# A change to a kernel

A Trainium2 kernel in raw Bass. Each change is traced through the code before it is run; then its result is given, and at the end why.

## The inputs

From the reference program:

~~~python
kernel_name = 'mk_gnn_ffn_d2_gnn_r8_821e35'
~~~

The reference program's inputs, by name, type and shape:

~~~text
x: float32 [6250, 256]
src: int32 [106250]
dst: int32 [106250]
edge_attr_64: float32 [106250, 64]
L0_gnn_W: float32 [256, 256]
L0_gnn_att_src: float32 [4, 64]
L0_gnn_att_dst: float32 [4, 64]
L0_gnn_bias: float32 [256]
L0_ffn_router_w1: float32 [256, 128]
L0_ffn_router_b1: float32 [128]
L0_ffn_router_w2: float32 [128, 6]
L0_ffn_router_b2: float32 [6]
L0_ffn_expert_w1: float32 [6, 256, 256]
L0_ffn_expert_b1: float32 [6, 256]
L0_ffn_expert_w2: float32 [6, 256, 256]
L0_ffn_expert_b2: float32 [6, 256]
L0_ffn_expert_w3: float32 [6, 256, 256]
L0_ffn_expert_b3: float32 [6, 256]
L1_gnn_W1: float32 [256, 320]
L1_gnn_W2: float32 [256, 256]
L1_gnn_att_l: float32 [1, 256]
L1_gnn_att_r: float32 [1, 256]
L1_gnn_bias: float32 [256]
L1_ffn_Wr: float32 [256, 8]
L1_ffn_br: float32 [8]
L1_ffn_W1: float32 [8, 256, 256]
L1_ffn_b1: float32 [8, 256]
L1_ffn_g1: float32 [8, 256]
L1_ffn_be1: float32 [8, 256]
L1_ffn_m1: float32 [8, 256]
L1_ffn_v1: float32 [8, 256]
L1_ffn_W2: float32 [8, 256, 256]
L1_ffn_b2: float32 [8, 256]
L1_ffn_g2: float32 [8, 256]
L1_ffn_be2: float32 [8, 256]
L1_ffn_m2: float32 [8, 256]
L1_ffn_v2: float32 [8, 256]
L1_ffn_Wo: float32 [8, 256, 256]
L1_ffn_bo: float32 [8, 256]
~~~

## The kernel

This version passes the check below. Parts that the changes do not touch are left out, as marked.

~~~python
from contextlib import ExitStack
import numpy as np
import concourse.bass as bass
from concourse import mybir
F32 = mybir.dt.float32
I32 = mybir.dt.int32
BF16 = mybir.dt.bfloat16
ALU = mybir.AluOpType
ACT = mybir.ActivationFunctionType
AX = mybir.AxisListType
P = 128
N = 6250
D = 256
TN = 125
NT = N // TN
E = 106250
EP = 125
EC = E // EP
C = 2
UE = P * C
UNITS = (E + (UE - 1) * NT) // UE
U = 8
SU = (UNITS + U - 1) // U
Q = U * C
CP = 4
V = Q // CP
# ... lines 27 to 32 stand in the diff
CUTS = (slice(0, 112), slice(112, 125))
ND = len(CUTS) * 16
MR = 6
BODIES = (SU + LAG) // RING
GT = 2
GN = GT * TN
NG = NT // GT
# ... lines 40 to 42 left out
assert UE == 1 << LOG_UE and (SU + LAG) % RING == 0 and RING * V % MR == 0 and SU * U <= KU * P and (NG + 1) % 2 == 0 and EP * EC == E
HEADS = (4, 1)
# ... lines 45 to 48 left out
XTILES = (2 * N + EXPERTS[0] * (XT - 1)) // XT
HI = XTILES * XT // P
assert HI <= P and (XTILES + 3 - 4 - 5) % 4 == 0 and NT % 4 == 2
def build(nc, a, out):
    ctx = ExitStack()
    with ctx:
        def sb(name, shape, dt=F32, scope=ctx):
            return scope.enter_context(nc.sbuf_tensor(name, shape, dt))
        sems = {}
        stage = [0]
        def S(name):
            if name not in sems:
                sems[name] = nc.alloc_semaphore(name=f"{name}_{stage[0]}")
            return sems[name]
# ... lines 63 to 67 left out
        def after(eng, name, count):
            if not isinstance(count, int) or count > 0:
                eng.wait_ge(S(name), count)
        def held(eng, name):
            eng.sem_inc(S(name), 1)
        def copy(out_, in_):
            return nc.vector.tensor_scalar(out_, in_, 1.0, None, ALU.mult)
        bank = [ctx.enter_context(nc.psum_tensor(f"bank{k}", [P, 512], F32)) for k in range(8)]
        pack_d = nc.dram_tensor("edge_pack", [EPAD, 2], I32).ap()
        dst_d = nc.dram_tensor("edge_dst", [2, EPAD], BF16).ap()
        ubase_d = nc.dram_tensor("unit_base", [KU * P], F32).ap()
        q_d = nc.dram_tensor("edge_q", [EPAD], F32).ap()
        unit_d = nc.dram_tensor("unit_table", [KU * P, 2], I32).ap()
# ... lines 81 to 83 left out
        X = sb("X", [TN, NT, D])
        ident = sb("ident", [P, P])
        iota_b = sb("iota_b", [P, P], BF16)
        nid = sb("nid", [P, NT])
        ones = sb("ones", [P, P])
        unit_i = sb("unit_i", [1, KU * P], I32)
        ubase = sb("ubase", [P, KU * P])
        unit_j = sb("unit_j", [1, KU * P], I32)
        unode = sb("unode", [P, KU * P])
# ... lines 93 to 96 left out
        fresh = sb("fresh", [P, KU * P])
        ue_bc = sb("ue_bc", [EP, AE])
# ... lines 99 to 106 left out
        def grouped(i, lag):
            return not isinstance(i, int) or lag <= i < NG + lag
        def late(i, k):
            return not isinstance(i, int) or i >= k
        def xtile(t):
            return X[:, bass.ds(t, 1), :].rearrange("p o d -> p (o d)")
        def rows(l, acc, pos_i, share, sc):
            H = HEADS[l]
            DH = D // H
            W = DH + 1
            HW = H * W
# ... lines 118 to 120 left out
            wraw = sb(p + "wraw", [P, 2, D + AE], F32, sc)
            xn = sb(p + "xn", [TN, 2, GT, D], F32, sc)
# ... lines 123 to 125 left out
            sd = sb(p + "sd", [TN, 4, GT], F32, sc)
            rs = sb(p + "rs", [TN, 4, GT], F32, sc)
            bias = sb(p + "bias", [TN, D], F32, sc)
            if l == 0:
                att = sb(p + "att", [P, 2, D], F32, sc)
# ... lines 131 to 137 stand in the diff
                lo_i = sb("lo_i", [EP, EC], I32, sc)
                hl = sb("hl", [EP, 2, EC], BF16, sc)
                base = sb("base", [P, NT], F32, sc)
# ... lines 141 to 148 stand in the diff
                int_u = sb("int_u", [P, KU], I32, sc)
                uf = sb("uf", [P, KU], F32, sc)
                tile_f = sb("tile_f", [P, NT], F32, sc)
                int_tile = sb("int_tile", [P, NT], I32, sc)
                bound = sb("bound", [P, NT], F32, sc)
                zeros = sb("zeros", [P, NT], F32, sc)
                ptr = sb("ptr", [P, NT + 1], F32, sc)
                width = sb("width", [P, NT], F32, sc)
                width_i = sb("width_i", [P, NT], I32, sc)
                nunit_i = sb("nunit_i", [P, NT], I32, sc)
                nunit = sb("nunit", [P, NT], F32, sc)
                ends = sb("ends", [P, NT], F32, sc)
                starts = sb("starts", [P, NT], F32, sc)
                off = sb("off", [P, NT], F32, sc)
                ge = sb("ge", [P, KU, NT], F32, sc)
                jf = sb("jf", [P, KU], F32, sc)
                hot = sb("hot", [P, KU, NT], F32, sc)
                sf = sb("sf", [P, KU], F32, sc)
                sf2 = sb("sf2", [P, KU], F32, sc)
                unit_t = sb("unit_t", [P, KU, 2], I32, sc)
                w1a = sb("w1a", [P, 2, AE], F32, sc)
                attl = sb("attl", [P, 2, 1], F32, sc)
                attl_b = sb("attl_b", [P, 2, EP], F32, sc)
            else:
# ... lines 173 to 175 left out
                T = sb(p + "T", [TN, 2, GT, W], F32, sc)
                yg = sb(p + "yg", [TN, 4, GT, 2, D], F32, sc)
            def run(eng, slot):
                paced(eng, slot, NG + 2, 4, 4, 3)
            with nc.Block() as block:
                @block.sync
                def _(sp):
                    def load_x(i, r):
                        for c in CUTS:
                            sp.dma_start(X[c, bass.ds(i * GT, GT), :], a["x"][bass.ds(i * GN, GN), :].rearrange("(u p) d -> p u d", p=TN)[c]).then_inc(S(p + f"x_in{r}"), 16)
                    if l == 0:
                        for c in CUTS:
                            sp.dma_start(dst_t[c, :], a["dst"].rearrange("(p c) -> p c", p=EP)[c]).then_inc(S("dst_in"), 16)
                        for i in range(4):
                            load_x(i, i)
                        for c in CUTS:
                            sp.dma_start(src_t[c, :], a["src"].rearrange("(p c) -> p c", p=EP)[c]).then_inc(S("src_in"), 16)
# ... lines 193 to 197 left out
                    sp.dma_start(bias[:, :], a[f"L{l}_gnn_bias"].rearrange("(o d) -> o d", o=1).broadcast_to([TN, D])).then_inc(S(p + "bias"), 16)
                    if l == 0:
                        sp.wait_ge(S("pads_set"), 1)
                        sp.dma_start(pack_d[E:EPAD, :].rearrange("(p c) k -> p c k", p=P), pad_pack[:, :, :]).then_inc(S("pad_out"), 16)
                        sp.dma_start(dst_d[:, E:EPAD].rearrange("k (p c) -> p k c", p=P), pad_hl[:, :, :]).then_inc(S("pad_out"), 16)
                        for k in (0, 1):
                            sp.dma_start(rows_d[k][N:N + 1, :], pad_row[:, 0:HEADS[k] * (D // HEADS[k] + 1)]).then_inc(S("pad_out"), 16)
                        sp.dma_start(q_d[E:EPAD].rearrange("(p c) -> p c", p=P), pad_q[:, :]).then_inc(S("pad_out"), 16)
                    def slot(i, r, t):
                        if l == 0 and (not isinstance(i, int) or i + 4 < NG):
                            sp.wait_ge(S(p + f"x_in{r}"), t * ND + ND)
                            held(sp, p + "x_seen")
                            load_x(i + 4, r)
                        if grouped(i, 2):
                            sp.wait_ge(S(p + "evac"), i - 1)
                            held(sp, p + "evac_seen")
                            from_ = acc[:, bass.ds((i - 2) * GT * HW, GT * HW)].rearrange("p (u w) -> p u w", u=GT) if l == 0 else T[:, r % 2, :, :]
                            for c in CUTS:
                                sp.dma_start(rows_d[l][bass.ds((i - 2) * GN, GN), :].rearrange("(u p) w -> p u w", p=TN)[c], from_[c]).then_inc(S(p + f"row_out{r % 2}"), 16)
# ... lines 217 to 222 stand in the diff
                        sp.wait_ge(S("pack_made"), 1)
# ... lines 224 to 238 stand in the diff
                    else:
                        run(sp, slot)
                    sp.wait_ge(S(p + "row_out0"), ND * ((NG + 1) // 2))
                    sp.wait_ge(S(p + "row_out1"), ND * (NG // 2))
                    held(sp, p + "rows_stored")
                @block.gpsimd
                def _(pool):
                    if l == 0:
                        nc.gpsimd.memset(ident[:, :], 0.0).then_inc(S("ident_zero"), 1)
                        nc.gpsimd.iota(int_n[:, :], pattern=[[1, P]], base=0, channel_multiplier=0)
# ... lines 249 to 254 stand in the diff
                                                base=0, pattern=[[-1, P]], channel_multiplier=1)
                        nc.gpsimd.memset(eps_ln[:, :], LN_EPS)
# ... lines 257 to 263 stand in the diff
                        nc.gpsimd.memset(pad_q[:, :], 0.0)
# ... lines 265 to 270 stand in the diff
                                pool.wait_ge(S(p + "added"), i - 3)
                            for u in range(GT):
                                for k in range(2):
                                    nc.gpsimd.indirect_dma_start(yg[:, i % 4, u, k, :], None, y_d,
                                                                 bass.IndirectOffsetOnAxis(ap=pos_i[:, i * GT + u, k:k + 1], axis=0)).then_inc(S(p + f"yg_in{i % 4}"), 16)
                @block.tensor
                def _(pe):
                    if l == 0:
                        pe.wait_ge(S("fills"), 1)
                        pe.wait_ge(S("attl_b"), 1)
# ... lines 281 to 286 stand in the diff
                            for k in range(2):
                                mm = nc.tensor.transpose(bank[k][:, o * P:(o + 1) * P], w2raw[:, o, k * P:(k + 1) * P], ident[:, :])
                        for k in range(2):
                            for o in range(2):
# ... lines 291 to 294 left out
                    def slot(i, r, t):
                        if grouped(i, 2):
                            pe.wait_ge(S(p + "xnT"), i - 1)
                            if late(i, 4):
                                pe.wait_ge(S(p + "evac"), i - 3)
                            for u in range(GT):
                                for k in range(2):
                                    mm = nc.tensor.matmul(bank[4 + r % 2 * 2 + u][0:TN, 0:NW], xnT[:, r % 2, k, u * TN:(u + 1) * TN], wext[:, k, :], start=(k == 0), stop=(k == 1))
                            mm.then_inc(S(p + "row_mm"), 1)
                        if grouped(i, 1):
                            pe.wait_ge(S(p + "xn"), i)
                            if late(i, 3):
                                pe.wait_ge(S(p + "xnT"), i - 2)
                            for u in range(GT):
# ... lines 309 to 318 stand in the diff
                        act.dma_start(wraw[:, :, 0:D], a["L0_gnn_W"].rearrange("(k p) n -> p k n", p=P)).then_inc(S(p + "w"), 16)
                        for s_, name in enumerate(("L0_gnn_att_src", "L0_gnn_att_dst")):
                            act.dma_start(att[:, s_, :], a[name].rearrange("(o h) d -> o (h d)", o=1).broadcast_to([P, D])).then_inc(S(p + "w"), 16)
                        act.dma_start(w1a[:, :, :], a["L1_gnn_W1"][:, D:D + AE].rearrange("(o p) f -> p o f", p=P)).then_inc(S("ue_in"), 16)
                        act.dma_start(attl[:, :, :], a["L1_gnn_att_l"].rearrange("z (o p) -> p o z", p=P), allow_slow_non_contiguous=True).then_inc(S("ue_in"), 16)
                        act.wait_ge(S("fills"), 1)
                        act.wait_ge(S("ue_mm"), 1)
                        nc.scalar.copy(ue_bc[:, :], bank[2][0:EP, 0:AE])
                    def slot(i, r, t):
                        if grouped(i, 2):
                            act.wait_ge(S(p + "row_mm"), i - 1)
                            if l == 1 and late(i, 4):
                                act.wait_ge(S(p + f"row_out{r % 2}"), (t * 2 + r // 2 - 1) * ND)
                            held(act, p + "mm_seen")
                            for u in range(GT):
                                to = acc[:, bass.ds(((i - 2) * GT + u) * HW, HW)] if l == 0 else T[:, r % 2, u, :]
                                nc.scalar.copy(ad[l][:, bass.ds(((i - 2) * GT + u) * H, H)], bank[4 + r % 2 * 2 + u][0:TN, HW:NW])
                                ins = nc.scalar.copy(to, bank[4 + r % 2 * 2 + u][0:TN, 0:HW])
                            ins.then_inc(S(p + "evac"), 1)
                        if grouped(i, 1):
# ... lines 339 to 342 left out
                        if grouped(i, 0):
                            act.wait_ge(S(p + "ag"), i * GT + GT)
                            nc.scalar.activation(sd[:, r, :], ag[:, r, :, 1], ACT.Sqrt, bias=eps_ln[0:TN, :]).then_inc(S(p + "sd"), 1)
                    if l == 1:
                        nc.scalar.activation(acc[:, :], ones[0:TN, 0:1].broadcast_to([TN, acc.shape[1]]), ACT.Copy, scale=0.0)
                    run(act, slot)
                @block.vector
                def _(v):
                    if l == 0:
                        v.wait_ge(S("iotas"), 1)
                        nc.vector.tensor_copy(iota_b[:, :], int_n[:, :])
                        nc.vector.tensor_copy(nid[:, :], int_nid[:, :])
                        nc.vector.tensor_copy(base[:, :], int_base[:, :]).then_inc(S("consts"), 1)
# ... lines 356 to 364 stand in the diff
                        for s_ in range(2):
                            nc.vector.tensor_tensor(prod[:, s_, :, :], wraw[:, :, 0:D], att[:, s_, :].unsqueeze(1).broadcast_to([P, 2, D]), ALU.mult).then_inc(S(p + "prod"), 1)
                        v.wait_ge(S(p + "prod"), 2)
                        pv = prod[:, :, :, :].rearrange("p s k (h d) -> p s k h d", h=H)
                        for k in range(2):
# ... lines 370 to 395 stand in the diff
                            if l == 0:
                                v.wait_ge(S(p + f"x_in{r}"), t * ND + ND)
                                held(v, p + "x_seen_v")
                            else:
                                v.wait_ge(S(p + f"yg_in{r}"), t * 64 + 64)
                                held(v, p + "yg_seen")
                                for u in range(GT):
                                    k = i * GT + u
                                    nc.vector.scalar_tensor_tensor(xtile(k), yg[:, r, u, 0, :], share[:, bass.ds(k, 1), 0:1].rearrange("p o d -> p (o d)"), xtile(k), ALU.mult, ALU.add).then_inc(S(p + "half"), 1)
                                for u in range(GT):
# ... lines 406 to 408 left out
                                    ins = nc.vector.scalar_tensor_tensor(xtile(k), yg[:, r, u, 1, :], share[:, bass.ds(k, 1), 1:2].rearrange("p o d -> p (o d)"), xtile(k), ALU.mult, ALU.add)
                                    ins.then_inc(S(p + "whole"), 1)
                        if grouped(i, 1):
                            v.wait_ge(S(p + "sd"), i)
                            nc.vector.reciprocal(rs[:, r1, :], sd[:, r1, :]).then_inc(S(p + "rs"), 1)
                        if grouped(i, 0):
                            for u in range(GT):
                                if l == 1:
                                    v.wait_ge(S(p + "whole"), i * GT + (u + 1))
# ... lines 418 to 421 left out
                        if grouped(i, 1):
# ... lines 423 to 426 left out
                            for u in range(GT):
                                ins = nc.vector.tensor_scalar(xn[:, (r - 1) % 2, u, :], xtile((i - 1) * GT + u), ag[:, r1, u, 0:1], rs[:, r1, u:u + 1], ALU.subtract, ALU.mult)
                            ins.then_inc(S(p + "xn"), 1)
                        if grouped(i, 0):
                            for u in range(GT):
# ... lines 432 to 484 stand in the diff
                        step(nc.vector.tensor_tensor(fresh[:, 1:KU * P], ubase[:, 1:KU * P], ubase[:, 0:KU * P - 1], ALU.not_equal))
                        nc.vector.tensor_scalar(fresh[:, :], fresh[:, :], -0.5, 2.0 * BIG, ALU.add, ALU.mult)
        def attention(l, acc, sc):
            H = HEADS[l]
            DH = D // H
            W = DH + 1
            HW = H * W
# ... lines 492 to 499 left out
            pack = sb(p + "pack", [P, RING, Q, 2], I32, sc)
            drow = sb(p + "drow", [2, U, UE], BF16, sc)
# ... lines 502 to 541 left out
            def hot(r, q):
# ... lines 543 to 546 left out
            def run(eng, slot):
                for i in range(SU + LAG):
                    slot(i, i % RING, i // RING)
# ... lines 550 to 557 left out
            with nc.Block() as block:
                @block.sync
                def _(sp):
                    regs = [[sp.alloc_register(f"{p}start{k}_{u}") for u in range(U)] for k in range(2)]
                    def slot(i, r, t):
# ... lines 563 to 572 left out
                        if has(i, 0):
                            sp.reg_load(regs[0], unit_i[0:1, bass.ds(i * U, U)])
                            for u in range(U):
                                s = sp.snap(regs[0][u], min_val=0, max_val=E)
                                sp.dma_start(pack[:, r, u * C:(u + 1) * C, :],
                                             pack_d[bass.ds(s, UE), :].rearrange("(p c) k -> p c k", p=P)).then_inc(S(p + f"pack_in{r}"), 16)
                            if l == 1:
                                for u in range(U):
                                    s = sp.snap(regs[0][u], min_val=0, max_val=E)
                                    sp.dma_start(qe[:, r, u * C:(u + 1) * C],
                                                 q_d[bass.ds(s, UE)].rearrange("(p c) -> p c", p=P)).then_inc(S(p + f"q_in{r}"), 16)
                        if has(i, 1):
                            sp.reg_load(regs[1], unit_i[0:1, bass.ds(i * U - U, U)])
                            for u in range(U):
# ... lines 587 to 591 left out
                                sp.dma_start(drow[:, u, :], dst_d[:, bass.ds(s, UE)]).then_inc(S(p + f"drow_in{(r - 1) % RING}"), 16)
# ... lines 593 to 595 left out
                    def slot(i, r, t):
                        if not has(i, 0):
                            return
                        pool.wait_ge(S(p + f"pack_in{r}"), filled(t, r, 0, 16 * U))
                        if isinstance(i, int) and i == RING - 1:
                            pool.wait_ge(S(p + "tab"), 6)
                        for u in range(U):
                            if late(i, RING):
                                after(pool, p + "summed", i * U - U * RING + (u + 1))
                            held(pool, p + "pool_seen")
                            for q in range(u * C, (u + 1) * C):
                                nc.gpsimd.indirect_dma_start(G[:, r, q, :], None, rows_d[l],
                                                             bass.IndirectOffsetOnAxis(ap=pack[:, r, q, 0:1], axis=0)).then_inc(S(p + f"rows_in{r}"), 16)
                    run(pool, slot)
                @block.tensor
                def _(pe):
                    def slot(i, r, t):
# ... lines 613 to 636 left out
                        if one:
# ... lines 638 to 648 left out
                            nc.tensor.transpose(rowT_ps[:, P:2 * P], dloc[:, r1, :, :].rearrange("p q h -> p (q h)"), ident[:, :]).then_inc(S(p + "rowT"), 1)
# ... lines 650 to 655 left out
                        if one:
# ... lines 657 to 659 left out
                            nc.tensor.transpose(selT_ps[:, QH:2 * QH], NEQ[:, 1:P + 1], ident[0:QH, 0:QH]).then_inc(S(p + "selT"), 1)
# ... lines 661 to 685 left out
                def _(act):
                    tile_regs = [[act.alloc_register(f"{p}atile{k}_{u}") for u in range(U)] for k in range(RING)]
                    def slot(i, r, t):
                        r1, r2 = (r - 1) % RING, (r - 2) % RING
                        one, two = has(i, 1), has(i, 2)
                        def place(v_):
# ... lines 692 to 696 left out
                            for k in range(2):
                                ins = nc.scalar.activation(mt_d[:, v_ % 2, k * C:(k + 1) * C, :],
                                                           bank[2 + v_ % 2][0:TN, k * UE:(k + 1) * UE].rearrange("p (e c) -> p c e", c=C), ACT.Abs,
                                                           bias=unode[0:TN, bass.ds(i * U - U + (2 * v_ + k), 1)])
                            ins.then_inc(S(p + "mt_abs"), 1)
                        def hit(v_):
# ... lines 703 to 707 left out
                            nc.scalar.activation(MT[:, turn(r, 1, v_), :, :], mt_d[:, v_ % 2, :, :], ACT.Relu, bias=ones[0:TN, 0:1], scale=-1.0).then_inc(S(p + "MT"), 1)
# ... lines 709 to 771 left out
                def _(v):
# ... lines 773 to 781 left out
                    if l == 0:
                        nc.vector.tensor_copy(tabf[:, :, 1, :], acc[:, :].rearrange("p (t h w) -> p t h w", h=H, w=W)[:, :, :, DH]).then_inc(S(p + "tab"), 1)
# ... lines 784 to 790 left out
                    nc.vector.tensor_tensor(tabr[:, :, :, :], tabf[:, :, :, :], tab[:, :, 0, :, :], ALU.subtract).then_inc(S(p + "tab"), 1)
# ... lines 792 to 794 left out
                    nc.vector.tensor_tensor(tab[:, :, 2, :, :], tabr[:, :, :, :], tab[:, :, 1, :, :], ALU.subtract).then_inc(S(p + "tab"), 1)
# ... lines 796 to 960 left out
        def dense_experts(acc, sc):
            NX = EXPERTS[1]
            W = D + 1
# ... lines 964 to 978 left out
            xn = sb(p + "xn", [TN, GT, D], F32, sc)
# ... lines 980 to 992 left out
            def run(eng, slot):
                paced(eng, slot, NG, 2, 4, 3)
            def follows(i):
                return not isinstance(i, int) or i + 1 < NG
            with nc.Block() as block:
# ... lines 998 to 1002 left out
                    def slot(i, r, t):
                        if late(i, 1):
                            sp.wait_ge(S(p + "group"), i)
                            held(sp, p + "group_seen")
                            for c in CUTS:
                                sp.dma_start(out_v[c, bass.ds((i - 1) * GT, GT), :], X[c, bass.ds((i - 1) * GT, GT), :]).then_inc(S("out_done"), 16)
# ... lines 1009 to 1066 left out
                    def slot(i, r, t):
                        for e in range(NX):
                            d = (e - 1) % NX
                            j = i if e else i - 1
                            if e or late(i, 1):
                                layer2(j, i * NX + e - 1, d)
                            layer1(i, r, e)
                            if e or late(i, 1):
                                layer3(j, i * NX + e - 1, d)
                            if follows(i):
                                if e == 2:
                                    turn(i + 1, 1 - r)
                                if e == 3:
                                    logits(i + 1, 1 - r)
                                if e == 5:
                                    turn_shares(i + 1, 1 - r)
                                if e == 6:
                                    last_bias(i + 1, 1 - r)
# ... lines 1085 to 1093 left out
                def _(act):
# ... lines 1095 to 1119 left out
                    def relu(q, i, n, e):
# ... lines 1121 to 1125 left out
                        for m in range(2):
                            ins = nc.scalar.activation((h1 if q == 0 else h2[:, e % 2, :, :])[:, m, :], bank[2 * q + m][:, 0:GN], ACT.Relu,
                                                       bias=bi_c[:, q, m, e:e + 1], scale=sc_c[:, q, m, e:e + 1])
                        ins.then_inc(S(p + f"h{q + 1}"), 1)
                    def slot(i, r, t):
                        if isinstance(i, int) and i == 3:
                            deviations(2, AHEAD, NG)
                        for e in range(NX):
                            if e or late(i, 1):
                                relu(1, i if e else i - 1, i * NX + e - 1, (e - 1) % NX)
                            relu(0, i, i * NX + e, e)
                            if follows(i):
                                if e == 2:
                                    turned(i + 1, 1 - r)
                                if e == 4:
                                    weigh(i + 1)
                                if e == 5:
                                    turned_shares(i + 1)
# ... lines 1144 to 1151 left out
                def _(v):
                    n = [0]
                    def step(ins):
                        n[0] += 1
                        ins.then_inc(S(p + "step"), 1)
                        v.wait_ge(S(p + "step"), n[0])
                    accv = acc.rearrange("p (t w) -> p t w", w=W)
# ... lines 1159 to 1201 left out
                    def add_bias(g):
# ... lines 1203 to 1205 left out
                        xt = X[:, bass.ds(g * GT, GT), :]
                        nc.vector.tensor_tensor(xt, xt, bank[6][0:TN, :].rearrange("p (u d) -> p u d", u=GT), ALU.add).then_inc(S(p + "b3"), 1)
                    def collect(i, r, m, e):
# ... lines 1209 to 1214 left out
                        for u in range(GT):
                            xt = xtile(i * GT + u)
# ... lines 1217 to 1259 left out
        def route(acc, wts, biases, lg, sc):
            NX = EXPERTS[0]
            H = HEADS[0]
            DH = D // H
            W = DH + 1
# ... lines 1265 to 1278 left out
            xn = sb(p + "xn", [TN, 4, GT, D], F32, sc)
            xnT = sb(p + "xnT", [P, 2, 2, GN], F32, sc)
            rhT = sb(p + "rhT", [P, 2, GN], F32, sc)
            def run(eng, slot):
                paced(eng, slot, NG + 3, 4, 4, 4)
            with nc.Block() as block:
                @block.sync
                def _(sp):
                    def slot(i, r, t):
                        if grouped(i, 1):
                            sp.wait_ge(S(p + "xn"), i)
                            held(sp, p + "xn_seen")
                            for c in CUTS:
                                sp.dma_start(xs_d[bass.ds((i - 1) * GN, GN), :].rearrange("(u p) d -> p u d", p=TN)[c], xn[c, (r - 1) % 4, :, :]).then_inc(S(p + f"xs_out{(r - 1) % 4}"), 16)
# ... lines 1293 to 1342 left out
                    def slot(i, r, t):
                        r1, r2 = (r - 1) % 2, r % 2
                        if grouped(i, 2):
                            act.wait_ge(S(p + "rh_mm"), i - 1)
                            if late(i, 4):
                                act.wait_ge(S(p + "lg_mm"), i - 3)
                            nc.scalar.activation(rhT[:, r2, :], bank[2 + r2][:, 0:GN], ACT.Relu, bias=br1[:, :]).then_inc(S(p + "rhT"), 1)
                        if grouped(i, 1):
                            act.wait_ge(S(p + "xT"), i)
                            if late(i, 3):
                                act.wait_ge(S(p + "rh_mm"), i - 2)
                            nc.scalar.copy(xnT[:, r1, :, :], bank[r1][:, :].rearrange("p (k n) -> p k n", k=2)[:, :, 0:GN]).then_inc(S(p + "xnT"), 1)
                        if grouped(i, 0):
                            act.wait_ge(S(p + "ag"), i * GT + GT)
                            nc.scalar.activation(sd[:, r, :], ag[:, r, :, 1], ACT.Sqrt, bias=eps_ln[0:TN, :]).then_inc(S(p + "sd"), 1)
                    run(act, slot)
                @block.vector
                def _(v):
                    accv = acc[:, :].rearrange("p (t w) -> p t w", w=W)
# ... lines 1362 to 1366 left out
                    def slot(i, r, t):
# ... lines 1368 to 1377 left out
                        if grouped(i, 0):
                            v.wait_ge(S(p + "y"), i * GT + GT)
                            held(v, p + "y_seen")
                            xt = X[:, bass.ds(i * GT, GT), :]
# ... lines 1382 to 1407 left out
        def sort(lg, pos_i, share, ids, tile_e, sc):
# ... lines 1409 to 1411 left out
            before = sb(p + "before", [TN, NX, NX], F32, sc)
# ... lines 1413 to 1425 left out
            whole = sb(p + "whole", [P, NX], F32, sc)
            zero = sb(p + "zero", [P, NX], F32, sc)
            ends = sb(p + "ends", [P, NX], F32, sc)
            first = sb(p + "first", [P, NX], F32, sc)
            pos = sb(p + "pos", [TN, NT, NX], F32, sc)
            part = sb(p + "part", [TN, 2, NT, NX], F32, sc)
# ... lines 1432 to 1436 left out
            xt = sb(p + "xt", [1, XTILES], F32, sc)
# ... lines 1438 to 1444 left out
            with nc.Block() as block:
                @block.gpsimd
                def _(pool):
# ... lines 1448 to 1453 left out
                    nc.gpsimd.affine_select(out=before[:, :, :], in_=before[:, :, :], compare_op=ALU.is_gt, fill=0.0, base=0,
                                            pattern=[[1, NX], [-1, NX]], channel_multiplier=0)
                    nc.gpsimd.affine_select(out=tri[:, :], in_=tri[:, :], compare_op=ALU.is_gt, fill=0.0, base=0,
                                            pattern=[[1, TN]], channel_multiplier=-1)
# ... lines 1458 to 1481 left out
                    def step(ins):
                        n[0] += 1
                        ins.then_inc(S(p + "step"), 1)
                        v.wait_ge(S(p + "step"), n[0])
# ... lines 1486 to 1545 left out
                            nc.vector.tensor_scalar(hot_hi[:, k, :], iota_b[0:TN, 0:HI], hi[:, bass.ds(j, 1)], nid[0:TN, bass.ds(t, 1)], ALU.is_equal, ALU.mult).then_inc(S(p + "hot"), 1)
# ... lines 1547 to 1551 left out
        def picked_experts(acc, wts, biases, ids, tile_e, sc):
# ... lines 1553 to 1574 left out
            def run(eng, slot):
                for i in range(XTILES + 3):
                    slot(i, i % 4, i // 4)
            def half(k, m):
                return bank[k][:, m * XT:(m + 1) * XT]
            with nc.Block() as block:
                @block.sync
                def _(sp):
                    def slot(i, r, t):
                        if not isinstance(i, int) or i < NE:
                            if late(i, ER):
                                sp.wait_ge(S(p + "q_mul"), i - ER + 1)
                            for c in CUTS:
                                sp.dma_start(ea_t[c, i % ER, :, :], ea_v[c, bass.ds(i * EB, EB), :]).then_inc(S(p + f"ea_in{i % ER}"), 16)
                        if has(i, 3):
                            sp.wait_ge(S(p + "y"), i - 2)
                            held(sp, p + "y_seen")
                            sp.dma_start(y_d[bass.ds((i - 3) * XT, XT), :].rearrange("(u p) d -> p u d", p=P), y[:, (r - 3) % 2, :, :]).then_inc(S(p + f"y_out{(r - 3) % 2}"), 16)
# ... lines 1593 to 1656 left out
                def _(act):
                    e_regs = [act.alloc_register(f"{p}act_e{k}") for k in range(4)]
                    def slot(i, r, t):
                        if has(i, 0):
                            act.reg_load(e_regs[r], tile_e[0:1, bass.ds(i, 1)])
                            act.wait_ge(S(p + "turned"), i + 1)
                            if late(i, 2):
                                act.wait_ge(S(p + "h1_mm"), i - 1)
                            nc.scalar.copy(xT[:, r % 2, :, :], bank[r % 2][:, :].rearrange("p (k n) -> p k n", k=2)).then_inc(S(p + "xT"), 1)
                        for q in range(2):
                            if has(i, q + 1):
                                e = act.snap(e_regs[(r - q - 1) % 4], min_val=0, max_val=NX - 1)
                                act.wait_ge(S(p + f"h{q + 1}_mm"), i - q)
                                if late(i, q + 3):
                                    act.wait_ge(S(p + ("h2_mm", "y_mm")[q]), i - q - 2)
                                held(act, p + "mm_seen")
                                for m in range(2):
                                    ins = nc.scalar.activation((h1, h2)[q][:, (r - q - 1) % 2, m, :], half(2 + 2 * q + (r - q - 1) % 2, m), ACT.Relu,
                                                               bias=biases[:, m, q, bass.ds(e, 1)])
                                ins.then_inc(S(p + f"h{q + 1}"), 1)
# ... lines 1677 to 1712 left out
        with ExitStack() as s0:
            acc = sb("acc0", [TN, NT * HEADS[0] * (D // HEADS[0] + 1)], F32, s0)
# ... lines 1715 to 1753 left out
~~~

## The check

Each version is built for the chip and then run in the instruction-level simulator with its race detector on. The run must end, and the outputs must be finite and agree with the reference within bounds. A version can fail by a data race, a semaphore race, a deadlock, NaN or inf, wrong values, a read of memory that it has not written, or a refusal by the build. The simulator fills memory that was never written with NaN and refuses most reads of bytes that still belong to an earlier tile.

## Change 1, to the kernel above

~~~diff
--- before.py
+++ after.py
@@ -27,6 +27,7 @@
 LOG_UE = 8
 EPAD = E + UE
 KU = 4
+SHIFT = 16384
 AE = 64
 RING = 3
 LAG = 5
@@ -131,7 +132,7 @@
                 prod = sb(p + "prod", [P, 2, 2, D], F32, sc)
                 src_t = sb("src_t", [EP, EC], I32, sc)
                 dst_t = sb("dst_t", [EP, EC], I32, sc)
-                dstf = sb("dstf", [EP, EC], F32, sc)
+                dstz = sb("dstz", [EP, EC], F32, sc)
                 pack_t = sb("pack_t", [EP, EC, 2], I32, sc)
                 pad_pack = sb("pad_pack", [P, C, 2], I32, sc)
                 pad_hl = sb("pad_hl", [P, 2, C], BF16, sc)
@@ -141,8 +142,14 @@
                 ub = sb("ub", [P, KU], F32, sc)
                 pad_q = sb("pad_q", [P, C], F32, sc)
                 pad_row = sb("pad_row", [1, HW], F32, sc)
-                below = sb("below", [EP, EC], F32, sc)
-                cnt = sb("cnt", [EP, NT + 1], F32, sc)
+                below = sb("below", [NT, EC], F32, sc)
+                int_col = sb("int_col", [P, 1], I32, sc)
+                col = sb("col", [P, 1], F32, sc)
+                whole = sb("whole", [EP, NT], F32, sc)
+                whole_n = sb("whole_n", [EP, NT], F32, sc)
+                torn = sb("torn", [EP, NT], F32, sc)
+                part = sb("part", [NT, 2], F32, sc)
+                part_d = sb("part_d", [NT, NT], F32, sc)
                 int_n = sb("int_n", [P, P], I32, sc)
                 int_nid = sb("int_nid", [P, NT], I32, sc)
                 int_base = sb("int_base", [P, NT], I32, sc)
@@ -217,6 +224,9 @@
                     if l == 0:
                         for i in range(4):
                             slot(i, i, 0)
+                        sp.wait_ge(S("units_made"), 1)
+                        sp.dma_start(unit_d.rearrange("(p k) t -> p k t", p=P), unit_t[:, :, :]).then_inc(S("unit_out"), 16)
+                        sp.dma_start(ubase_d.rearrange("(p k) -> p k", p=P), ub[:, :]).then_inc(S("unit_out"), 16)
                         with sp.Fori(0, (NG - 9) // 4) as it:
                             for r in range(4):
                                 slot(it * 4 + (4 + r), r, it + 1)
@@ -224,15 +234,12 @@
                         for c in CUTS:
                             sp.dma_start(pack_d[0:E, :].rearrange("(p c) k -> p c k", p=EP)[c], pack_t[c, :, :]).then_inc(S("pack_out"), 16)
                             sp.dma_start(dst_d[:, 0:E].rearrange("k (p c) -> p k c", p=EP)[c], hl[c, :, :]).then_inc(S("pack_out"), 16)
-                        for i in range(NG - 5, NG + 2):
-                            slot(i, i % 4, i // 4)
-                        sp.wait_ge(S("units_made"), 1)
-                        sp.dma_start(unit_d.rearrange("(p k) t -> p k t", p=P), unit_t[:, :, :]).then_inc(S("unit_out"), 16)
-                        sp.dma_start(ubase_d.rearrange("(p k) -> p k", p=P), ub[:, :]).then_inc(S("unit_out"), 16)
                         sp.wait_ge(S("unit_out"), 32)
                         sp.dma_start(ubase[:, :], ubase_d.rearrange("(o u) -> o u", o=1).broadcast_to([P, KU * P])).then_inc(S("ubase_in"), 16)
                         sp.dma_start(unit_j[:, :], unit_d.rearrange("(o u) t -> o u t", o=1)[:, :, 1], allow_slow_non_contiguous=True).then_inc(S("unit_in"), 16)
                         sp.dma_start(unit_i[:, :], unit_d.rearrange("(o u) t -> o u t", o=1)[:, :, 0], allow_slow_non_contiguous=True).then_inc(S("unit_in"), 16)
+                        for i in range(NG - 5, NG + 2):
+                            slot(i, i % 4, i // 4)
                         sp.wait_ge(S("pad_out"), 80)
                         sp.wait_ge(S("pack_out"), 2 * ND)
                         sp.wait_ge(S("unit_in"), 32)
@@ -249,6 +256,7 @@
                         nc.gpsimd.iota(int_nid[:, :], pattern=[[TN, NT]], base=0, channel_multiplier=1)
                         nc.gpsimd.iota(int_base[:, :], pattern=[[TN, NT]], base=0, channel_multiplier=0)
                         nc.gpsimd.iota(int_tile[:, :], pattern=[[1, NT]], base=0, channel_multiplier=0)
+                        nc.gpsimd.iota(int_col[:, :], pattern=[[0, 1]], base=TN - SHIFT, channel_multiplier=TN)
                         nc.gpsimd.iota(int_u[:, :], pattern=[[1, KU]], base=0, channel_multiplier=KU).then_inc(S("iotas"), 1)
                         pool.wait_ge(S("ident_zero"), 1)
                         nc.gpsimd.affine_select(out=ident[:, :], in_=ident[:, :], compare_op=ALU.not_equal, fill=1.0,
@@ -257,7 +265,7 @@
                         nc.gpsimd.memset(eps_bn[:, :], BN_EPS)
                         nc.gpsimd.memset(ones[:, :], 1.0)
                         nc.gpsimd.memset(zeros[:, :], 0.0)
-                        nc.gpsimd.memset(cnt[:, :], 0.0).then_inc(S("fills"), 1)
+                        nc.gpsimd.memset(ptr[:, 0:1], 0.0).then_inc(S("fills"), 1)
                         nc.gpsimd.memset(pad_hl[:, 0, :], -1.0)
                         nc.gpsimd.memset(pad_hl[:, 1, :], 0.0)
                         nc.gpsimd.memset(ones_bf[:, :], 1.0)
@@ -265,6 +273,14 @@
                         nc.gpsimd.memset(pad_row[:, :], 0.0)
                         nc.gpsimd.memset(pad_pack[:, :, 0:1], N)
                         nc.gpsimd.memset(pad_pack[:, :, 1:2].bitcast(F32), -1.0).then_inc(S("pads_set"), 1)
+                        pool.wait_ge(S(p + "bias"), 16)
+                        def slot(i, r, t):
+                            if grouped(i, 1):
+                                pool.wait_ge(S(p + "xn"), i)
+                                held(pool, p + "xn_seen_pool")
+                                xt = X[:, bass.ds((i - 1) * GT, GT), :]
+                                nc.gpsimd.tensor_tensor(xt, xt, bias[:, :].unsqueeze(1).broadcast_to([TN, GT, D]), ALU.add).then_inc(S(p + "shifted"), 1)
+                        run(pool, slot)
                     else:
                         for i in range(NG):
                             if i >= 4:
@@ -281,6 +297,9 @@
                         for o in range(2):
                             mm = nc.tensor.matmul(bank[2][0:EP, 0:AE], attl_b[:, o, :], w1a[:, o, :], start=(o == 0), stop=(o == 1))
                         mm.then_inc(S("ue_mm"), 1)
+                        pe.wait_ge(S("torn"), 1)
+                        nc.tensor.matmul(bank[3][0:NT, :], torn[:, :], dstz[:, 0:512], start=True, stop=True)
+                        nc.tensor.matmul(bank[6][0:NT, 0:EC - 512], torn[:, :], dstz[:, 512:EC], start=True, stop=True).then_inc(S("row_picked"), 1)
                     else:
                         pe.wait_ge(S(p + "w"), 64)
                         for o in range(2):
@@ -309,10 +328,11 @@
                                 for k in range(2):
                                     mm = nc.tensor.transpose(bank[(r - 1) % 2][:, k * 256 + u * TN:k * 256 + (u + 1) * TN], xn[:, (r - 1) % 2, u, k * P:(k + 1) * P], ident[0:TN, 0:TN])
                             mm.then_inc(S(p + "xT"), 1)
+                        if l == 0 and isinstance(i, int) and i == 1:
+                            pe.wait_ge(S("part_d"), 1)
+                            nc.tensor.matmul(bank[7][:, 0:NT], ones[0:EP, :], whole_n[:, :], start=True, stop=False)
+                            nc.tensor.matmul(bank[7][:, 0:NT], ones[0:NT, :], part_d[:, :], start=False, stop=True).then_inc(S("ptr_mm"), 1)
                     run(pe, slot)
-                    if l == 0:
-                        pe.wait_ge(S("counted"), NT)
-                        nc.tensor.matmul(bank[3][:, 0:NT + 1], ones[0:EP, :], cnt[:, :], start=True, stop=True).then_inc(S("ptr_mm"), 1)
                 @block.scalar
                 def _(act):
                     if l == 0:
@@ -356,9 +376,18 @@
                         nc.vector.tensor_copy(uf[:, :], int_u[:, :])
                         nc.vector.tensor_copy(tile_f[:, :], int_tile[:, :])
                         v.wait_ge(S("consts"), 1)
-                        nc.vector.tensor_scalar(bound[:, :], base[:, :], float(TN), None, ALU.add).then_inc(S("bound"), 1)
+                        nc.vector.tensor_scalar(bound[:, :], base[:, :], float(TN - SHIFT), None, ALU.add).then_inc(S("bound"), 1)
+                        nc.vector.tensor_copy(col[:, :], int_col[:, :]).then_inc(S("bound"), 1)
                         v.wait_ge(S("ue_in"), 32)
                         nc.vector.tensor_copy(attl_b[:, :, :], attl[:, :, :].broadcast_to([P, 2, EP])).then_inc(S("attl_b"), 1)
+                        v.wait_ge(S("dst_in"), ND)
+                        nc.vector.tensor_scalar(dstz[:, :], dst_t[:, :], float(-SHIFT), None, ALU.add).then_inc(S("dstz"), 1)
+                        v.wait_ge(S("bound"), 2)
+                        v.wait_ge(S("dstz"), 1)
+                        nc.vector.tensor_scalar(whole[:, :], bound[0:EP, :], dstz[:, EC - 1:EC], None, ALU.is_gt).then_inc(S("whole"), 1)
+                        v.wait_ge(S("whole"), 1)
+                        nc.vector.scalar_tensor_tensor(torn[:, :], bound[0:EP, :], dstz[:, 0:1], whole[:, :], ALU.is_gt, ALU.subtract).then_inc(S("torn"), 1)
+                        nc.vector.tensor_scalar(whole_n[:, :], whole[:, :], float(EC), None, ALU.mult).then_inc(S("whole"), 1)
                         v.wait_ge(S(p + "w"), 48)
                         nc.vector.tensor_copy(wext[:, :, 0:HW].rearrange("p k (h w) -> p k h w", h=H)[:, :, :, 0:DH],
                                               wraw[:, :, 0:D].rearrange("p k (h d) -> p k h d", h=H))
@@ -370,26 +399,51 @@
                             nc.vector.tensor_reduce(wext[:, k, 0:HW].rearrange("p (h w) -> p h w", h=H)[:, :, DH], pv[:, 0, k, :, :], AX.X, ALU.add)
                             ins = nc.vector.tensor_reduce(wext[:, k, HW:NW], pv[:, 1, k, :, :], AX.X, ALU.add)
                         ins.then_inc(S(p + "wext"), 1)
-                        v.wait_ge(S("dst_in"), ND)
-                        nc.vector.tensor_copy(dstf[:, :], dst_t[:, :]).then_inc(S("dstf"), 1)
-                        v.wait_ge(S("bound"), 1)
-                        v.wait_ge(S("fills"), 1)
-                        v.wait_ge(S("dstf"), 1)
                     else:
                         v.wait_ge(S(p + "w2T"), 1)
                         for k in range(2):
                             nc.vector.tensor_copy(wext[:, k, 0:D], bank[k][:, 0:D])
                             nc.vector.tensor_copy(wext[:, k, D:D + 1], bank[2 + k][:, 0:1])
                         nc.vector.tensor_copy(wext[:, :, D + 1:D + 2], attr[:, :, :]).then_inc(S(p + "wext"), 1)
-                    v.wait_ge(S(p + "bias"), 16)
-                    def count(t):
-                        if isinstance(t, int) and t == 0:
-                            pass
-                        else:
-                            v.wait_ge(S("counted"), t)
-                            held(v, "count_seen")
-                        nc.vector.tensor_scalar(below[:, :], dstf[:, :], bound[0:EP, bass.ds(t, 1)], 0.0, ALU.is_lt, ALU.add,
-                                                accum_out=cnt[:, bass.ds(t + 1, 1)]).then_inc(S("counted"), 1)
+                    if l == 1:
+                        v.wait_ge(S(p + "bias"), 16)
+                    n = [0]
+                    def step(ins):
+                        n[0] += 1
+                        ins.then_inc(S("unit_step"), 1)
+                        v.wait_ge(S("unit_step"), n[0])
+                    def torn_rows():
+                        v.wait_ge(S("row_picked"), 1)
+                        nc.vector.tensor_scalar(below[:, 0:512], bank[3][0:NT, :], col[0:NT, :], 0.0, ALU.is_lt, ALU.add, accum_out=part[:, 0:1])
+                        step(nc.vector.tensor_scalar(below[:, 512:EC], bank[6][0:NT, 0:EC - 512], col[0:NT, :], 0.0, ALU.is_lt, ALU.add, accum_out=part[:, 1:2]))
+                        step(nc.vector.tensor_tensor(part[:, 0:1], part[:, 0:1], part[:, 1:2], ALU.add))
+                        v.wait_ge(S("fills"), 1)
+                        v.wait_ge(S("whole"), 2)
+                        nc.vector.tensor_scalar(part_d[:, :], ident[0:NT, 0:NT], part[:, 0:1], None, ALU.mult).then_inc(S("part_d"), 1)
+                    def tile_units():
+                        v.wait_ge(S("ptr_mm"), 1)
+                        step(nc.vector.tensor_copy(ptr[:, 1:NT + 1], bank[7][:, 0:NT]))
+                        step(nc.vector.tensor_tensor(width[:, :], ptr[:, 1:NT + 1], ptr[:, 0:NT], ALU.subtract))
+                        step(nc.vector.tensor_scalar(width_i[:, :], width[:, :], float(UE - 1), None, ALU.add))
+                        step(nc.vector.tensor_scalar(nunit_i[:, :], width_i[:, :], LOG_UE, None, ALU.arith_shift_right))
+                        step(nc.vector.tensor_copy(nunit[:, :], nunit_i[:, :]))
+                        step(nc.vector.tensor_tensor_scan(ends[:, :], nunit[:, :], zeros[:, :], 0.0, ALU.add, ALU.add))
+                        step(nc.vector.tensor_tensor(starts[:, :], ends[:, :], nunit[:, :], ALU.subtract))
+                        step(nc.vector.scalar_tensor_tensor(off[:, :], starts[:, :], -float(UE), ptr[:, 0:NT], ALU.mult, ALU.add))
+                    def unit_table():
+                        step(nc.vector.tensor_tensor(ge[:, :, :], uf[:, :].unsqueeze(2).broadcast_to([P, KU, NT]),
+                                                     ends[:, :].unsqueeze(1).broadcast_to([P, KU, NT]), ALU.is_ge))
+                        step(nc.vector.tensor_reduce(jf[:, :], ge[:, :, :], AX.X, ALU.add))
+                        step(nc.vector.tensor_scalar(jf[:, :], jf[:, :], float(NT - 1), None, ALU.min))
+                        step(nc.vector.tensor_tensor(hot[:, :, :], jf[:, :].unsqueeze(2).broadcast_to([P, KU, NT]),
+                                                     tile_f[:, :].unsqueeze(1).broadcast_to([P, KU, NT]), ALU.is_equal))
+                        step(nc.vector.tensor_tensor(hot[:, :, :], hot[:, :, :], off[:, :].unsqueeze(1).broadcast_to([P, KU, NT]), ALU.mult))
+                        step(nc.vector.tensor_reduce(sf[:, :], hot[:, :, :], AX.X, ALU.add))
+                        step(nc.vector.scalar_tensor_tensor(sf2[:, :], uf[:, :], float(UE), sf[:, :], ALU.mult, ALU.add))
+                        step(nc.vector.tensor_scalar(sf2[:, :], sf2[:, :], float(E), None, ALU.min))
+                        nc.vector.tensor_scalar(ub[:, :], jf[:, :], float(TN), None, ALU.mult)
+                        nc.vector.tensor_copy(unit_t[:, :, 0], sf2[:, :])
+                        nc.vector.tensor_copy(unit_t[:, :, 1], jf[:, :]).then_inc(S("units_made"), 1)
                     def slot(i, r, t):
                         r1 = (r - 1) % 4
                         if grouped(i, 0):
@@ -432,53 +486,27 @@
                                 v.wait_ge(S(p + "st"), i * GT + (u + 1))
                                 held(v, p + "st_seen")
                                 nc.vector.bn_aggr(ag[:, r, u, :], st[:, r, u, :]).then_inc(S(p + "ag"), 1)
-                        if grouped(i, 1):
+                        if l == 1 and grouped(i, 1):
                             v.wait_ge(S(p + "xn"), i)
                             held(v, p + "xn_seen")
                             xt = X[:, bass.ds((i - 1) * GT, GT), :]
                             nc.vector.tensor_tensor(xt, xt, bias[:, :].unsqueeze(1).broadcast_to([TN, GT, D]), ALU.add)
-                        if l == 0 and grouped(i, 0):
-                            for u in range(GT):
-                                count(i * GT + u)
+                        if l == 0 and isinstance(i, int) and i == 0:
+                            torn_rows()
+                        if l == 0 and isinstance(i, int) and i == 1:
+                            tile_units()
+                        if l == 0 and isinstance(i, int) and i == 2:
+                            unit_table()
                         if l == 0 and isinstance(i, int) and i == 3:
                             v.wait_ge(S("src_in"), ND)
                             nc.vector.tensor_copy(pack_t[:, :, 0], src_t[:, :])
-                            nc.vector.tensor_copy(pack_t[:, :, 1].bitcast(F32), dstf[:, :])
+                            nc.vector.tensor_copy(pack_t[:, :, 1].bitcast(F32), dst_t[:, :])
                             nc.vector.tensor_scalar(lo_i[:, :], dst_t[:, :], P - 1, None, ALU.bitwise_and).then_inc(S("lo"), 1)
                             v.wait_ge(S("lo"), 1)
                             nc.vector.tensor_copy(hl[:, 1, :], lo_i[:, :])
                             nc.vector.tensor_tensor(hl[:, 0, :], dst_t[:, :], lo_i[:, :], ALU.subtract).then_inc(S("pack_made"), 1)
                     run(v, slot)
                     if l == 0:
-                        n = [0]
-                        def step(ins):
-                            n[0] += 1
-                            ins.then_inc(S("unit_step"), 1)
-                            v.wait_ge(S("unit_step"), n[0])
-                        v.wait_ge(S("ptr_mm"), 1)
-                        step(nc.vector.tensor_copy(ptr[:, :], bank[3][:, 0:NT + 1]))
-                        step(nc.vector.tensor_tensor(width[:, :], ptr[:, 1:NT + 1], ptr[:, 0:NT], ALU.subtract))
-                        step(nc.vector.tensor_scalar(width_i[:, :], width[:, :], float(UE - 1), None, ALU.add))
-                        step(nc.vector.tensor_scalar(nunit_i[:, :], width_i[:, :], LOG_UE, None, ALU.arith_shift_right))
-                        step(nc.vector.tensor_copy(nunit[:, :], nunit_i[:, :]))
-                        step(nc.vector.tensor_tensor_scan(ends[:, :], nunit[:, :], zeros[:, :], 0.0, ALU.add, ALU.add))
-                        step(nc.vector.tensor_tensor(starts[:, :], ends[:, :], nunit[:, :], ALU.subtract))
-                        step(nc.vector.scalar_tensor_tensor(off[:, :], starts[:, :], -float(UE), ptr[:, 0:NT], ALU.mult, ALU.add))
-                        step(nc.vector.tensor_tensor(ge[:, :, :], uf[:, :].unsqueeze(2).broadcast_to([P, KU, NT]),
-                                                     ends[:, :].unsqueeze(1).broadcast_to([P, KU, NT]), ALU.is_ge))
-                        step(nc.vector.tensor_reduce(jf[:, :], ge[:, :, :], AX.X, ALU.add))
-                        step(nc.vector.tensor_scalar(jf[:, :], jf[:, :], float(NT - 1), None, ALU.min))
-                        step(nc.vector.tensor_tensor(hot[:, :, :], jf[:, :].unsqueeze(2).broadcast_to([P, KU, NT]),
-                                                     tile_f[:, :].unsqueeze(1).broadcast_to([P, KU, NT]), ALU.is_equal))
-                        step(nc.vector.tensor_tensor(hot[:, :, :], hot[:, :, :], off[:, :].unsqueeze(1).broadcast_to([P, KU, NT]), ALU.mult))
-                        step(nc.vector.tensor_reduce(sf[:, :], hot[:, :, :], AX.X, ALU.add))
-                        step(nc.vector.scalar_tensor_tensor(sf2[:, :], uf[:, :], float(UE), sf[:, :], ALU.mult, ALU.add))
-                        step(nc.vector.tensor_scalar(sf2[:, :], sf2[:, :], float(E), None, ALU.min))
-                        nc.vector.tensor_scalar(ub[:, :], jf[:, :], float(TN), None, ALU.mult)
-                        nc.vector.tensor_copy(unit_t[:, :, 0], sf2[:, :])
-                        nc.vector.tensor_copy(unit_t[:, :, 1], jf[:, :]).then_inc(S("units_made"), 1)
-                        accv = acc[:, :].rearrange("p (t w) -> p t w", w=W)
-                        v.wait_ge(S(p + "evac"), NG)
                         v.wait_ge(S("ubase_in"), 16)
                         nc.vector.tensor_scalar(unode[:, :], ubase[:, :], nid[:, 0:1], -1.0, ALU.add, ALU.mult)
                         nc.vector.memset(fresh[:, 0:1], 1.0)
~~~

### Trace

1. The diff, hunk by hunk.
 - `SHIFT = 16384` is added.
 - `dstf` becomes `dstz`.
 - `below` shrinks to NT partitions and `cnt` goes. `int_col`, `col`, `whole`, `whole_n`, `torn`, `part` and `part_d` arrive.
 - Sync: the unit table stores move up to after slots 0..3. The reloads move to before slots 20..26.
 - Pool: an iota fills `int_col`, a memset of `ptr[:, 0:1]` carries `fills`, and a paced loop adds `bias` to X.
 - PE prelude: two matmuls go to bank 3 and bank 6 (`row_picked`). PE slot 1: two matmuls go to bank 7 (`ptr_mm`). The tail matmul goes.
 - Vector prelude: shifted `bound`, `col`, `dstz`, `whole`, `torn`, `whole_n`. The `bias` wait becomes l==1 only, and `count` goes.
 - Vector slots 0, 1 and 2 run `torn_rows`, `tile_units` and `unit_table`. Slot 3 packs from `dst_t`. The tail loses its unit steps and the `evac` wait.

2. Arithmetic. NT=50, EC=850, EP=125. `bound[t]` = 125t+125-16384, from -16259 to -10134. `dstz` lies in -16384..-10135. `col[t]` is 125+125t-16384, the same as `bound[t]`, on partition t. `whole[p,t]` is 1 if the row's last edge lies below the bound. `torn` is (first below) minus whole, so 1 only on a row that straddles the bound. The unit scheme already treats each tile's edges as a contiguous range, so at most one row straddles each bound.

3. Question: what does a tile with no straddling row count? The matmul then yields 0 across its row, and 0 < `col` is false because `col` is negative. The count is 0, and 850 × whole rows is the entire answer. For t=49 the bound is -10134, every edge is below, all 125 rows are whole, and 125·850 = 106250 = E. The shift is what makes this case right. The picked integers are below 2^14 and multiplied by 1, and the later sum stays below 2^24.

4. `ptr`. Bank 7 gets `ones[0:EP]`ᵀ·`whole_n` with start, then `ones[0:NT]`ᵀ·`part_d` with stop. `part_d` is diagonal, so its column sum is `part`. Every partition receives the count. The copy goes to `ptr[:, 1:NT+1]`, and column 0 comes from Pool's memset under `fills`, which `torn_rows` waits for in slot 0, ahead of slot 1. The old code zeroed that column through `cnt`. Covered.

5. First-write check of the prelude. `col` follows the `iotas` wait, and the `int_col` iota precedes the one that increments it. `bound` reaches 2 after `col`; `uf` and `tile_f` are earlier on the same queue. `dstz` follows `dst_in` >= ND and is waited on before `whole`. `torn` waits for `whole` 1. PE waits for `torn`, which follows the vector's wait for `dstz`. `whole_n` carries the second `whole`, waited on before `part_d`, and PE's `part_d` wait inherits that.

6. Bank 6 and bank 7 are also row outputs: `bank[4 + r % 2 * 2 + u]`. Slot 2 uses banks 4, 5; slot 3 uses 6, 7. Can PE slot 3 overwrite before the vector has read? PE slot 2 runs `pe.wait_ge(S(p + "xn"), i)` with i=2. The second `xn` increment comes in vector slot 2, after slot 1's `tile_units`, whose `step` has waited for the bank 7 copy. The bank 6 read is in slot 0, with its step wait. PE slot 3 follows PE slot 2, so both banks are free. Bank 3 has no row user, and transposes use banks 0 and 1. The Trainium skill makes bank × quadrant the unit of collision; here each pair is ordered.

7. Could the new waits form a cycle? PE's prelude needs `torn`, which needs `dst_in`, the first Sync loads, and `ue_in` from ACT's early DMAs. The vector does not wait for anything later from PE there. Vector slot 0 waits for `row_picked`, a PE prelude result. PE slot 1 waits for `xn` 1, issued in vector slot 1 ahead of `tile_units`, then `part_d` from slot 0, then gives `ptr_mm`. No cycle.

8. Sync's `units_made` wait stands after slot 3. Slot 3 needs `evac` 2, fed by `xn` 2 from vector slot 2, and loads for groups 4..7 are already issued. `src_in` was issued in the prelude. `unit_out` >= 32 needs both whole DMAs and is awaited before the reloads; later Sync slots 20..26 depend only on `x_in` and `evac`. It drains.

9. Pool's bias add. `pads_set` comes before Pool's `bias` wait, so Sync, which awaits `pads_set` after issuing bias, is not blocked. In trip i, Pool waits `xn` >= i and adds to group i-1. Vector's `xn` tensor_scalar on that group carries the increment on its last u; the bn reads of that group were a slot earlier. Trip 1 touches X tiles 0,1; trip 12 tiles 22,23; trip 25 tiles 48,49; trip 26 is skipped by `grouped(26, 1)`. Loads then write groups i+4. All operands are SBUF, which GpSimd may access, and each core reads only its own partitions in place.

10. `shifted` has no printed waiter. The printed X readers in other stages lie beyond this Block's end; the code for the join there is not printed. The l==1 vector add likewise leaves the stage without an increment, though on another engine, so this is the least closed point.

11. Removed vector waits. `xn` reuse is governed by omitted lines 423 to 426, while the removed wait guarded only the in-place X add that has gone. The removed `evac` wait stood in the vector's own tail, where nothing reads `acc` or a row bank; Sync's slot 26 waits for `evac` 25 before `rows_stored`. `accv` has no printed user afterwards, and `step` is now defined above `run`, so the `fresh` steps still find it. `fills` is not needed before slot 0's end.

12. Legality and accumulators. The matmul outputs are 512 and 338 fp32 columns in one bank each. Each VectorE count has one PSUM input plus a SBUF pointer scalar. `part[:, 0:1]` and `part[:, 1:2]` are separate, and the step after the second covers the first on the in-order queue. Starts are all at partition 0. Growth is about 0.6 KiB, small.

13. Forecast: no fault is established. The riskiest new access is the bank 6/7 borrowing, closed by `pe.wait_ge(S(p + "xn"), i)` in PE slot 2; the unwaited `shifted` leaves some doubt at the Block's end. A pass is expected.

Verdict before the run: it passes the check (chance of passing: 82 in 100).

### Result

The version passed the check. It also gave the right result on a Trainium2 chip.

## Why change 1 passed

A near version failed with a data race:

~~~text
PsumBankConflict: PSUM bank conflict (core 0): Activation READ(bank2) and the earlier PE WRITE(bank2) both use PSUM bank 2, partitions 0-31, and nothing orders them: the earlier instruction is PE instruction #4 and engine Activation is only synchronized with PE instructions through #2.
Prior Instruction I-514 :  PE Matmult out=[dt.float32@bank2_set+128:[[512, 50], [1, 338]]] in=[dt.float32@dstz_set+512:[[850, 125], [1, 338]], dt.float32@torn_set:[[50, 125], [1, 50]]] start_tensor_calc=True stop_tensor_calc=True tile_size=(128, 64) tile_position=(0, 0)  update:S[row_picked_0]++1
[cut]
~~~

From that version to this one (the hunks that bear on the fault; 2 others are left out):

~~~diff
--- before.py
+++ after.py
@@ -300,5 +300,5 @@
                         pe.wait_ge(S("torn"), 1)
                         nc.tensor.matmul(bank[3][0:NT, :], torn[:, :], dstz[:, 0:512], start=True, stop=True)
-                        nc.tensor.matmul(bank[2][0:NT, P:P + EC - 512], torn[:, :], dstz[:, 512:EC], start=True, stop=True).then_inc(S("row_picked"), 1)
+                        nc.tensor.matmul(bank[6][0:NT, 0:EC - 512], torn[:, :], dstz[:, 512:EC], start=True, stop=True).then_inc(S("row_picked"), 1)
                     else:
                         pe.wait_ge(S(p + "w"), 64)
@@ -416,5 +416,5 @@
                         v.wait_ge(S("row_picked"), 1)
                         nc.vector.tensor_scalar(below[:, 0:512], bank[3][0:NT, :], col[0:NT, :], 0.0, ALU.is_lt, ALU.add, accum_out=part[:, 0:1])
-                        step(nc.vector.tensor_scalar(below[:, 512:EC], bank[2][0:NT, P:P + EC - 512], col[0:NT, :], 0.0, ALU.is_lt, ALU.add, accum_out=part[:, 1:2]))
+                        step(nc.vector.tensor_scalar(below[:, 512:EC], bank[6][0:NT, 0:EC - 512], col[0:NT, :], 0.0, ALU.is_lt, ALU.add, accum_out=part[:, 1:2]))
                         step(nc.vector.tensor_tensor(part[:, 0:1], part[:, 0:1], part[:, 1:2], ALU.add))
                         v.wait_ge(S("fills"), 1)
~~~

The easiest break is PSUM scratch space for the new prelude matmuls. ACT empties bank 2 with `nc.scalar.copy(ue_bc[:, :], bank[2][0:EP, 0:AE])`, ordered only by `act.wait_ge(S("ue_mm"), 1)`. PE's next gate is `pe.wait_ge(S("torn"), 1)`, a Vector result that says nothing of that copy.

The near version sent the second picked block to `bank[2][0:NT, P:P + EC - 512]`. Its message names exactly this: ACT's read of bank 2 against PE instruction #4, with ACT synchronized through #2, the second `ue_mm` matmul. The columns are disjoint (0 to 63 against 128 to 465), but the message counts bank and partitions, and the Trainium skill's PSUM page states the same bank × quadrant rule.

Writing `bank[6][0:NT, 0:EC - 512]` keeps it right. ACT first reads bank 6 after `row_mm` 2. PE writes that in slot 3, after passing `pe.wait_ge(S(p + "xn"), i)` with i = 2. Vector gives `xn` 2 only in slot 2, after its bank 6 read in slot 0 has closed with `step`.

The trace in hindsight. The forecast was right. Step 6 decided it: banks 6 and 7 are free before slot 3's row matmuls. It dealt with later users of the borrowed banks but did not test bank 2's pending ACT copy into `ue_bc`, the hazard the near run exposed, so the reason for leaving bank 2 alone is missing. Recounted: bounds -16259 to -10134, 338 columns, 612 bytes of growth, Sync slots 20 to 26.

Step 10's doubt about `shifted` rested on the unprinted join at the Block's end; the pass shows that no checked race came of it. Step 11 relied in part on omitted lines for `xn` reuse.

To carry over. When a change borrows a PSUM bank for early scratch, check that the new write is ordered after every other engine's pending read of that bank, disjoint columns included, and that the scratch read is finished before the bank's next writer.
